# A change to a kernel

A Trainium2 kernel in raw Bass. Each change is traced through the code before it is run; then its result is given, and at the end why.

## The kernel

This version passes the check below.

~~~python
import concourse.bass as bass
from concourse import mybir
from contextlib import ExitStack
import numpy as np
P = 128
FEATURES = 27
DIM = 128
DENSE = 16
MACRO = 2 * P
N_ONE_HOT = 11
GROUP = 4
def feature_order(table_rows):
    one_hot = sorted(range(len(table_rows)), key=lambda f: (table_rows[f], f))[:N_ONE_HOT]
    return [f for f in range(len(table_rows)) if f not in one_hot], one_hot
def pair_blocks():
    return [(1, 0, 8, 0, 8, 8), (1, 0, 16, 0, 8, 16), (1, 0, 24, 0, 2, 24), (3, 8, 4, 0, 4, 4), (6, 4, 2, 0, 2, 2),
            (13, 2, 1, 0, 1, 1), (26, 1, 0, 0, 1, 1)]
def pair_rows(order):
    rows = []
    for count, step, r0, c0, height, width in pair_blocks():
        for b in range(count):
            for r in range(height):
                for c in range(width):
                    j, i = order[b * step + r0 + r + 1], order[b * step + c0 + c]
                    rows.append(max(i, j) * (max(i, j) - 1) // 2 + min(i, j))
    assert sorted(rows) == list(range(FEATURES * (FEATURES - 1) // 2))
    return rows
def build(nc, dense_t, index_t, ids_t, tables, w1, b1, w2, b2, w3, out):
    f32, f32r, i32 = mybir.dt.float32, mybir.dt.float32r, mybir.dt.int32
    ALU, ACT = mybir.AluOpType, mybir.ActivationFunctionType
    gathered, one_hot = feature_order([t.shape[0] for t in tables])
    NG, NO = len(gathered), len(one_hot)
    MACROS = ids_t.shape[0]
    LAST = MACROS - 1
    TILES = 2 * MACROS
    ROWS_P = 125
    CHUNKS = [tables[f].shape[0] // ROWS_P for f in one_hot]
    WIDTHS = sorted(set(CHUNKS))
    HID1, HID2 = w2.shape
    NJ = FEATURES - 1
    BLOCK = 32
    QUADS = P // 4
    BANK = 512
    QB = QUADS // 2
    PAIRS = FEATURES * NJ // 2
    KC = 3
    K_PAIRS = PAIRS - 2 * P
    K_LAST = K_PAIRS + DENSE + 1
    N1, N2 = HID1 // P, HID2 // P
    TG = NG // GROUP
    RING = 2 * TG
    SLOTS = 3
    OHR = 8
    BANKS = 4
    GROUPS = [(k, 2) for k in range(0, NO - 1, 2)] + [(NO - 1, 1)]
    STEPS = [(k, n, c) for k, n in GROUPS for c in range(CHUNKS[k])]
    OPM = len(STEPS)
    FIRST_STEP = [STEPS.index((k, n, 0)) for k, n in GROUPS] + [OPM]
    assert NG == TG * GROUP and all(CHUNKS[k] == CHUNKS[k + n - 1] for k, n in GROUPS)
    assert all(tables[f].shape[0] == ROWS_P * c for f, c in zip(one_hot, CHUNKS)) and N2 == 2
    STAGE = [k % 4 for k in range(NO - 1)] + [3]
    STAGE_USE = [STAGE[:k].count(STAGE[k]) for k in range(NO)]
    bank_uses = [("look", 0, g) for g in range(4)]
    for m in range(MACROS):
        bank_uses += [("turn", 2 * m, g) for g in range(TG)] + [("look", m, 4), ("look", m, 5)]
        bank_uses += [("look", m + 1, g) for g in (0, 1) if m < LAST]
        bank_uses += [("turn", 2 * m + 1, g) for g in range(TG)]
        bank_uses += [("look", m + 1, g) for g in (2, 3) if m < LAST]
    use_of = {u: i for i, u in enumerate(bank_uses)}
    ctx = ExitStack()
    with ctx:
        def sb(name, shape, dt=f32):
            return ctx.enter_context(nc.sbuf_tensor(name, shape, dt))
        def sem(name):
            return ctx.enter_context(nc.semaphore(name))
        ident = sb("ident", [P, P])
        row_ids = {w: sb(f"row_ids{w}", [P, w]) for w in WIDTHS}
        table_hi = [sb(f"table_hi{k}", [P, CHUNKS[k], DIM], f32r) for k in range(NO)]
        table_lo = [sb(f"table_lo{k}", [P, CHUNKS[k], DIM], f32r) for k in range(NO)]
        index = sb("index", [P, TILES * NG], i32)
        rows = [sb(f"rows{r}", [P, GROUP * DIM]) for r in range(RING)]
        id_rows = sb("id_rows", [P, NO, MACRO], i32)
        hot = [sb(f"hot{s}", [P, 2, MACRO], f32r) for s in range(OHR)]
        emb = [sb(f"emb{s}", [P, QUADS, 4, FEATURES]) for s in range(SLOTS)]
        byj = sb("byj", [P, 2, NJ, BLOCK])
        feats = sb("feats", [P, 2, PAIRS])
        feats_t = sb("feats_t", [P, KC, MACRO])
        w1_sb = sb("w1_sb", [P, KC, HID1])
        w2_sb = sb("w2_sb", [P, N1, HID2])
        b2_sb = sb("b2_sb", [P, N2])
        w3_sb = sb("w3_sb", [P, N2])
        h1 = sb("h1", [P, N1, MACRO])
        h2 = sb("h2", [P, N2, MACRO])
        ones = sb("ones", [P, 1])
        weighed_h2 = sb("weighed_h2", [P, MACRO])
        y_row = sb("y_row", [1, MACRO])
        late_emb = emb[2][:, :, :, :].rearrange("p q s f -> p (q s f)")
        late_byj = byj[:, :, :, :].rearrange("p h j i -> p (h j i)")
        def stage(k):
            w = CHUNKS[k]
            free = late_byj[:, 0:w * DIM] if STAGE[k] == 3 else late_emb[:, STAGE[k] * 1024:STAGE[k] * 1024 + w * DIM]
            return free.rearrange("p (c d) -> p c d", c=w)
        look = [ctx.enter_context(nc.psum_tensor(f"look{i}", [P, BANK], f32)) for i in range(BANKS)]
        prod = ctx.enter_context(nc.psum_tensor("prod", [P, 2, BANK], f32))
        mlp = [ctx.enter_context(nc.psum_tensor(f"mlp{i}", [P, BANK], f32)) for i in range(2)]
        tail_banks = [[mlp[1], mlp[0], mlp[0], mlp[1]], [look[0], look[1], look[2], look[3]]]
        zeroed = sem("zeroed")
        consts_made = sem("consts_made")
        pads_set = sem("pads_set")
        weights_in = sem("weights_in")
        stage_in = [sem(f"stage_in{s}") for s in range(4)]
        hi_made = sem("hi_made")
        lo_made = sem("lo_made")
        index_in = sem("index_in")
        rows_in = [sem(f"rows_in{r}") for r in range(RING)]
        ids_in = [sem(f"ids_in{g}") for g in range(len(GROUPS))]
        hot_made = sem("hot_made")
        hot_used = sem("hot_used")
        turned_rows = sem("turned_rows")
        look_read = sem("look_read")
        prod_full = sem("prod_full")
        blocks_turned = sem("blocks_turned")
        pairs_packed = sem("pairs_packed")
        dense_in = sem("dense_in")
        turned_full, turned_read = sem("turned_full"), sem("turned_read")
        l1_full, l1_read = sem("l1_full"), sem("l1_read")
        l2_full, l2_read = sem("l2_full"), sem("l2_read")
        h2_half_weighed = sem("h2_half_weighed")
        h2_weighed = sem("h2_weighed")
        l3_full, l3_read = sem("l3_full"), sem("l3_read")
        y_out = sem("y_out")
        N_WEIGHTS = KC + 4
        block = ctx.enter_context(nc.Block())
        @block.sync
        def _(sp):
            def load_table(k):
                if STAGE_USE[k] > 0:
                    before = max(x for x in range(k) if STAGE[x] == STAGE[k])
                    sp.wait_ge(lo_made, before + 1)
                rows_of = tables[one_hot[k]].rearrange("(p c) d -> p c d", c=CHUNKS[k])
                for lo, hi in ((0, 112), (112, ROWS_P)):
                    sp.dma_start(stage(k)[lo:hi, :, :], rows_of[lo:hi, :, :]).then_inc(stage_in[STAGE[k]], 16)
            def load_ids(m, g):
                k, n = GROUPS[g]
                if m > 0:
                    sp.wait_ge(hot_made, (m - 1) * OPM + FIRST_STEP[g + 1])
                sp.dma_start(id_rows[:, k:k + n, :],
                             ids_t[m:m + 1, k:k + n, :].broadcast_to([P, n, MACRO])).then_inc(ids_in[g], 16)
            def load_weights():
                for c in range(KC):
                    n = P if c < KC - 1 else K_LAST - 1
                    sp.dma_start(w1_sb[0:n, c, :], w1[c * P:c * P + n, :]).then_inc(weights_in, 16)
                sp.dma_start(w1_sb[K_LAST - 1:K_LAST, KC - 1, :], b1).then_inc(weights_in, 16)
                sp.dma_start(w2_sb[:, :, :], w2.rearrange("(c p) n -> p c n", p=P)).then_inc(weights_in, 16)
                sp.dma_start(b2_sb[:, :], b2).then_inc(weights_in, 16)
                sp.dma_start(w3_sb[:, :], w3).then_inc(weights_in, 16)
            def store_y(u):
                sp.wait_ge(l3_read, u + 1)
                sp.dma_start(out[u * MACRO:(u + 1) * MACRO, :].rearrange("b o -> o b"),
                             y_row[0:1, :]).then_inc(y_out, 16)
            def store_last_y(h):
                sp.wait_ge(l3_read, LAST + h + 1)
                at = LAST * MACRO + h * P
                sp.dma_start(out[at:at + P, :].rearrange("b o -> o b"),
                             y_row[0:1, h * P:(h + 1) * P]).then_inc(y_out, 16)
            load_table(0)
            load_ids(0, 0)
            load_table(1)
            load_table(2)
            load_table(3)
            load_ids(0, 1)
            load_ids(0, 2)
            for k in range(4, NO):
                load_table(k)
                if k in (4, 6, 8):
                    load_ids(0, k // 2 + 1)
            load_weights()
            for m in range(1, MACROS):
                for g in range(len(GROUPS)):
                    load_ids(m, g)
                if m >= 3:
                    store_y(m - 3)
            store_y(LAST - 2)
            store_y(LAST - 1)
            store_last_y(0)
            store_last_y(1)
            sp.wait_ge(y_out, 16 * (MACROS + 1))
        @block.gpsimd
        def _(pool):
            nc.gpsimd.memset(ident[:, :], 0.0).then_inc(zeroed, 1)
            for w in WIDTHS:
                nc.gpsimd.iota(row_ids[w][:, :], pattern=[[1, w]], base=0, channel_multiplier=w,
                               allow_small_or_imprecise_dtypes=True).then_inc(consts_made, 1)
            pool.wait_ge(zeroed, 1)
            nc.gpsimd.affine_select(out=ident[:, :], in_=ident[:, :], compare_op=ALU.not_equal, fill=1.0,
                                    base=0, pattern=[[-1, P]], channel_multiplier=1).then_inc(consts_made, 1)
            pool.wait_ge(index_in, 16)
            for t in range(TILES):
                for g in range(TG):
                    r = (t * TG + g) % RING
                    if t >= 2:
                        pool.wait_ge(turned_rows, (t - 2) * TG + g + 1)
                    for i in range(GROUP):
                        f = gathered[g * GROUP + i]
                        at = t * NG + g * GROUP + i
                        nc.gpsimd.indirect_dma_start(
                            out=rows[r][:, i * DIM:(i + 1) * DIM], out_offset=None, in_=tables[f],
                            in_offset=bass.IndirectOffsetOnAxis(ap=index[:, at:at + 1], axis=0),
                        ).then_inc(rows_in[r], 16)
        @block.tensor
        def _(pe):
            pe.wait_ge(consts_made, len(WIDTHS) + 1)
            pe.wait_ge(pads_set, 3)
            def open_bank(use):
                i = use_of[use]
                if i >= BANKS:
                    pe.wait_ge(look_read, i - BANKS + 1)
                return look[i % BANKS]
            def turn_rows(t, first=0, last=TG):
                for g in range(first, last):
                    r = (t * TG + g) % RING
                    bank = open_bank(("turn", t, g))
                    pe.wait_ge(rows_in[r], 16 * GROUP * ((t * TG + g) // RING + 1))
                    for i in range(GROUP):
                        done = nc.tensor.transpose(bank[:, i * P:(i + 1) * P], rows[r][:, i * DIM:(i + 1) * DIM],
                                                   ident[:, :])
                    done.then_inc(turned_rows, 1)
            def look_up(m, g, t=None, quads=()):
                k, n = GROUPS[g]
                bank = open_bank(("look", m, g))
                if m == 0:
                    pe.wait_ge(lo_made, k + n)
                for c in range(CHUNKS[k]):
                    x = m * OPM + FIRST_STEP[g] + c
                    pe.wait_ge(hot_made, x + 1)
                    for i in range(n):
                        seen = hot[x % OHR][0:ROWS_P, i, :]
                        half = bank[:, i * MACRO:(i + 1) * MACRO]
                        nc.tensor.matmul(half, table_hi[k + i][0:ROWS_P, c, :], seen,
                                         start=(c == 0 and i == 0), stop=False, skip_group_check=True)
                        last = nc.tensor.matmul(half, table_lo[k + i][0:ROWS_P, c, :], seen,
                                                start=False, stop=(c == CHUNKS[k] - 1), skip_group_check=True)
                    last.then_inc(hot_used, 1)
                    if quads and quads[c + 1] > quads[c]:
                        products(t, quads[c], quads[c + 1])
            def products(t, lo, hi):
                if lo == 0:
                    pe.wait_ge(look_read, max(use_of["turn", t, TG - 1], use_of["look", t // 2, 5]) + 1)
                    if t > 0:
                        pe.wait_ge(blocks_turned, t)
                e = emb[t % SLOTS]
                for q in range(lo, hi):
                    bank = prod[:, q // QB, 0:NJ * QB].rearrange("p (j q) -> p j q", q=QB)
                    for s in range(4):
                        last = nc.tensor.matmul(bank[BLOCK * s:BLOCK * s + NJ, :, q % QB],
                                                e[:, q, s, 0:NJ], e[:, q, s, 1:FEATURES],
                                                start=True, stop=True, tile_position=(0, BLOCK * s))
                if hi == QUADS:
                    last.then_inc(prod_full, 1)
            def turn_chunk(c, h, bank, at):
                n = P if c < KC - 1 else K_PAIRS
                return nc.tensor.transpose(bank[0:n, at:at + P], feats[:, h, c * P:c * P + n], ident[:, :])
            def layer1_units(bank, at, n, lo, hi):
                for c in range(KC):
                    k = P if c < KC - 1 else K_LAST
                    done = nc.tensor.matmul(bank[:, at:at + hi - lo], w1_sb[0:k, c, n * P:(n + 1) * P],
                                            feats_t[0:k, c, lo:hi], start=(c == 0), stop=(c == KC - 1))
                return done
            def layer2_units(bank, at, n, lo, hi):
                for c in range(N1):
                    done = nc.tensor.matmul(bank[:, at:at + hi - lo], w2_sb[:, c, n * P:(n + 1) * P],
                                            h1[:, c, lo:hi], start=(c == 0), stop=(c == N1 - 1))
                return done
            def turn_feats(u):
                pe.wait_ge(pairs_packed, u + 1)
                if u > 0:
                    pe.wait_ge(l2_read, u)
                for c in (0, 1):
                    for h in range(2):
                        last = turn_chunk(c, h, mlp[0], c * MACRO + h * P)
                last.then_inc(turned_full, 1)
                if u > 0:
                    pe.wait_ge(l3_read, u)
                for h in range(2):
                    last = turn_chunk(2, h, mlp[1], h * P)
                last.then_inc(turned_full, 1)
            def layer1(u):
                pe.wait_ge(turned_read, u * 2 + 2)
                pe.wait_ge(dense_in, u * 16 + 16)
                if u == 0:
                    pe.wait_ge(weights_in, 16 * N_WEIGHTS)
                for n in range(N1):
                    last = layer1_units(mlp[n // 2], (n % 2) * MACRO, n, 0, MACRO)
                    if n % 2 == 1:
                        last.then_inc(l1_full, 1)
            def layer2(u):
                pe.wait_ge(l1_read, u * 2 + 2)
                for n in range(N2):
                    last = layer2_units(mlp[0], n * MACRO, n, 0, MACRO)
                last.then_inc(l2_full, 1)
            def layer3(u):
                pe.wait_ge(h2_weighed, u + 1)
                nc.tensor.matmul(mlp[1][0:1, 0:MACRO], ones[:, :], weighed_h2[:, :],
                                 start=True, stop=True).then_inc(l3_full, 1)
            def turn_tail(h):
                pe.wait_ge(pairs_packed, LAST + h + 1)
                for c in range(KC):
                    last = turn_chunk(c, h, tail_banks[h][0], c * P)
                last.then_inc(turned_full, 1)
            def layer1_tail(h):
                pe.wait_ge(turned_read, LAST * 2 + h + 1)
                if h == 0:
                    pe.wait_ge(dense_in, LAST * 16 + 16)
                    pe.wait_ge(l2_read, LAST)
                for n in range(N1):
                    last = layer1_units(tail_banks[h][1], n * P, n, h * P, (h + 1) * P)
                last.then_inc(l1_full, 1)
            def layer2_tail(h):
                pe.wait_ge(l1_read, LAST * 2 + h + 1)
                for n in range(N2):
                    last = layer2_units(tail_banks[h][2], n * P, n, h * P, (h + 1) * P)
                last.then_inc(l2_full, 1)
            def layer3_tail(h):
                pe.wait_ge(l2_read, LAST + h + 1)
                if h == 0:
                    pe.wait_ge(l3_read, LAST)
                for c in range(N2):
                    last = nc.tensor.matmul(tail_banks[h][3][0:1, 0:P], w3_sb[:, c:c + 1], h2[:, c, h * P:(h + 1) * P],
                                            start=(c == 0), stop=(c == N2 - 1))
                last.then_inc(l3_full, 1)
            FIRST_QUADS = (0, 0, 0, 0, 0, 4, 8, 12, 16)
            THEN_QUADS = (16, 18, 20, 22, 24, 26, 28, 30, 32)
            def macro(m):
                turn_rows(2 * m)
                look_up(m, 4)
                look_up(m, 5)
                if m > 1:
                    layer3(m - 2)
                if m < LAST:
                    look_up(m + 1, 0, 2 * m, FIRST_QUADS)
                if m > 0:
                    turn_feats(m - 1)
                if m < LAST:
                    look_up(m + 1, 1, 2 * m, THEN_QUADS)
                else:
                    products(2 * m, 0, QUADS)
                if m > 0:
                    layer1(m - 1)
                if m < LAST:
                    turn_rows(2 * m + 1)
                if m > 0:
                    layer2(m - 1)
                if m < LAST:
                    look_up(m + 1, 2, 2 * m + 1, FIRST_QUADS)
                    look_up(m + 1, 3, 2 * m + 1, THEN_QUADS)
            for g in range(4):
                look_up(0, g)
            for m in range(MACROS):
                macro(m)
            turn_rows(TILES - 1, 0, TG - 1)
            turn_tail(0)
            layer1_tail(0)
            layer3(LAST - 1)
            layer2_tail(0)
            turn_rows(TILES - 1, TG - 1, TG)
            layer3_tail(0)
            products(TILES - 1, 0, QUADS)
            turn_tail(1)
            layer1_tail(1)
            layer2_tail(1)
            layer3_tail(1)
        @block.scalar
        def _(act):
            def load_dense(u):
                if u > 0:
                    act.wait_ge(l1_full, u * 2)
                act.dma_start(feats_t[K_PAIRS:K_PAIRS + DENSE, KC - 1, :],
                              dense_t[:, u * MACRO:(u + 1) * MACRO]).then_inc(dense_in, 16)
            def round_table(k):
                act.wait_ge(stage_in[STAGE[k]], 32 * (STAGE_USE[k] + 1))
                nc.scalar.copy(table_hi[k][0:ROWS_P, :, :], stage(k)[0:ROWS_P, :, :]).then_inc(hi_made, 1)
            def copy_turned(t, first=0, last=TG):
                for g in range(first, last):
                    act.wait_ge(turned_rows, t * TG + g + 1)
                    nc.scalar.copy(emb[t % SLOTS][:, :, :, g * GROUP:(g + 1) * GROUP].rearrange("p q s f -> p f s q"),
                                   look[use_of["turn", t, g] % BANKS][:, :].rearrange("p (f s q) -> p f s q", s=4, q=QUADS)
                                   ).then_inc(look_read, 1)
            def copy_looked_up(m, g):
                k, n = GROUPS[g]
                act.wait_ge(hot_used, m * OPM + FIRST_STEP[g + 1])
                bank = look[use_of["look", m, g] % BANKS][:, 0:n * MACRO].rearrange("p (f b) -> p f b", f=n)
                for h in range(2):
                    done = nc.scalar.copy(
                        emb[(2 * m + h) % SLOTS][:, :, :, NG + k:NG + k + n].rearrange("p q s f -> p f s q"),
                        bank[:, :, h * P:(h + 1) * P].rearrange("p f (s q) -> p f s q", s=4))
                done.then_inc(look_read, 1)
            def relu1(u):
                for i in range(2):
                    act.wait_ge(l1_full, u * 2 + i + 1)
                    nc.scalar.activation(h1[:, 2 * i:2 * i + 2, :].rearrange("p n b -> p (n b)"),
                                         mlp[i][:, :], ACT.Relu).then_inc(l1_read, 1)
            def relu2(u):
                act.wait_ge(l2_full, u + 1)
                if u > 0:
                    act.wait_ge(h2_weighed, u)
                else:
                    act.wait_ge(weights_in, 16 * N_WEIGHTS)
                for n in range(N2):
                    done = nc.scalar.activation(h2[:, n, :], mlp[0][:, n * MACRO:(n + 1) * MACRO], ACT.Relu,
                                                bias=b2_sb[:, n:n + 1])
                done.then_inc(l2_read, 1)
            def relu1_tail(h):
                act.wait_ge(l1_full, LAST * 2 + h + 1)
                nc.scalar.activation(h1[:, :, h * P:(h + 1) * P],
                                     tail_banks[h][1][:, :].rearrange("p (n b) -> p n b", n=N1),
                                     ACT.Relu).then_inc(l1_read, 1)
            def relu2_tail(h):
                act.wait_ge(h2_weighed, LAST)
                act.wait_ge(l2_full, LAST + h + 1)
                for n in range(N2):
                    done = nc.scalar.activation(h2[:, n, h * P:(h + 1) * P], tail_banks[h][2][:, n * P:(n + 1) * P],
                                                ACT.Relu, bias=b2_sb[:, n:n + 1])
                done.then_inc(l2_read, 1)
            def macro(m):
                copy_turned(2 * m)
                copy_looked_up(m, 4)
                copy_looked_up(m, 5)
                if m < LAST:
                    act.wait_ge(prod_full, 2 * m + 1)
                    copy_looked_up(m + 1, 0)
                    copy_looked_up(m + 1, 1)
                if m > 0:
                    relu1(m - 1)
                    load_dense(m)
                if m < LAST:
                    copy_turned(2 * m + 1)
                if m > 0:
                    relu2(m - 1)
                if m < LAST:
                    copy_looked_up(m + 1, 2)
                    copy_looked_up(m + 1, 3)
            act.dma_start(index[:, :], index_t).then_inc(index_in, 16)
            act.wait_ge(pads_set, 3)
            load_dense(0)
            for k in range(4):
                round_table(k)
            for g in range(4):
                round_table(2 * g + 4)
                if 2 * g + 5 < NO:
                    round_table(2 * g + 5)
                copy_looked_up(0, g)
            for m in range(MACROS):
                macro(m)
            copy_turned(TILES - 1, 0, TG - 1)
            relu1_tail(0)
            relu2_tail(0)
            copy_turned(TILES - 1, TG - 1, TG)
            relu1_tail(1)
            relu2_tail(1)
        @block.vector
        def _(dve):
            nc.vector.memset(prod[:, :, :], 0.0).then_inc(pads_set, 1)
            nc.vector.memset(feats_t[96:P, KC - 1, :], 1.0).then_inc(pads_set, 1)
            nc.vector.memset(ones[:, :], 1.0).then_inc(pads_set, 1)
            dve.wait_ge(consts_made, len(WIDTHS) + 1)
            def make_rest(k):
                dve.wait_ge(hi_made, k + 1)
                nc.vector.tensor_tensor(table_lo[k][0:ROWS_P, :, :], stage(k)[0:ROWS_P, :, :],
                                        table_hi[k][0:ROWS_P, :, :].bitcast(f32), ALU.subtract).then_inc(lo_made, 1)
            def make_hot(m, g, first=0, last=None):
                k, n = GROUPS[g]
                if first == 0:
                    dve.wait_ge(ids_in[g], 16 * (m + 1))
                for c in range(first, CHUNKS[k] if last is None else last):
                    x = m * OPM + FIRST_STEP[g] + c
                    if x >= OHR:
                        dve.wait_ge(hot_used, x - OHR + 1)
                    nc.vector.tensor_scalar(hot[x % OHR][0:ROWS_P, 0:n, :], id_rows[0:ROWS_P, k:k + n, :],
                                            row_ids[CHUNKS[k]][0:ROWS_P, c:c + 1], None, ALU.is_equal
                                            ).then_inc(hot_made, 1)
            def copy_feats_t(u):
                dve.wait_ge(turned_full, u * 2 + 1)
                nc.vector.tensor_copy(feats_t[:, 0:2, :].rearrange("p c b -> p (c b)"), mlp[0][:, :]).then_inc(turned_read, 1)
                dve.wait_ge(turned_full, u * 2 + 2)
                nc.vector.tensor_copy(feats_t[0:K_PAIRS, 2, :], mlp[1][0:K_PAIRS, 0:MACRO]).then_inc(turned_read, 1)
            def copy_tail(h):
                dve.wait_ge(turned_full, LAST * 2 + h + 1)
                bank = tail_banks[h][0]
                nc.vector.tensor_copy(feats_t[:, 0:2, h * P:(h + 1) * P],
                                      bank[:, 0:2 * P].rearrange("p (c b) -> p c b", c=2))
                nc.vector.tensor_copy(feats_t[0:K_PAIRS, 2, h * P:(h + 1) * P],
                                      bank[0:K_PAIRS, 2 * P:3 * P]).then_inc(turned_read, 1)
            def turn_blocks(t):
                dve.wait_ge(prod_full, t + 1)
                if t >= 2:
                    dve.wait_ge(pairs_packed, t // 2)
                nc.vector.transpose(byj[:, t % 2, :, :],
                                    prod[:, :, 0:NJ * QB].rearrange("p b (j q) -> p j b q", q=QB)
                                    ).then_inc(blocks_turned, 1)
            def pack_pairs(m, lo, hi):
                dve.wait_ge(blocks_turned, 2 * m + hi)
                if m > 0:
                    dve.wait_ge(turned_full, 2 * m)
                cells = byj[:, lo:hi, :, :].rearrange("p h j i -> p h (j i)")
                to = 0
                for count, step, r0, c0, height, width in pair_blocks():
                    at, size = r0 * BLOCK + c0, count * height * width
                    if count == 1:
                        part = byj[:, lo:hi, r0:r0 + height, c0:c0 + width]
                        packed = feats[:, lo:hi, to:to + size].rearrange("p h (r c) -> p h r c", r=height)
                    elif height == 1:
                        part = cells[:, :, at:NJ * BLOCK:step * (BLOCK + 1)]
                        packed = feats[:, lo:hi, to:to + size]
                    else:
                        span = step * (BLOCK + 1)
                        part = cells[:, :, 0:count * span].rearrange("p h (b x) -> p h b x", x=span)
                        part = part[:, :, :, r0 * BLOCK:(r0 + height) * BLOCK]
                        part = part.rearrange("p h b (r i) -> p h b r i", i=BLOCK)[:, :, :, :, c0:c0 + width]
                        packed = feats[:, lo:hi, to:to + size].rearrange("p h (b r c) -> p h b r c", b=count, r=height)
                    done = nc.vector.tensor_copy(packed, part)
                    to += size
                done.then_inc(pairs_packed, 1)
            def weigh_h2(u):
                dve.wait_ge(l2_read, u + 1)
                if u > 0:
                    dve.wait_ge(l3_full, u)
                nc.vector.tensor_scalar(weighed_h2[:, :], h2[:, 0, :], w3_sb[:, 0:1], None, ALU.mult
                                        ).then_inc(h2_half_weighed, 1)
                dve.wait_ge(h2_half_weighed, u + 1)
                nc.vector.scalar_tensor_tensor(weighed_h2[:, :], h2[:, 1, :], w3_sb[:, 1:2], weighed_h2[:, :],
                                               ALU.mult, ALU.add).then_inc(h2_weighed, 1)
            def copy_y(u):
                dve.wait_ge(l3_full, u + 1)
                if u > 0:
                    dve.wait_ge(y_out, u * 16)
                nc.vector.tensor_copy(y_row[0:1, :], mlp[1][0:1, 0:MACRO]).then_inc(l3_read, 1)
            def copy_tail_y(h):
                dve.wait_ge(l3_full, LAST + h + 1)
                if h == 0:
                    dve.wait_ge(y_out, LAST * 16)
                nc.vector.tensor_copy(y_row[0:1, h * P:(h + 1) * P], tail_banks[h][3][0:1, 0:P]).then_inc(l3_read, 1)
            def macro(m):
                make_hot(m, 4, 6)
                make_hot(m, 5)
                if m > 0:
                    pack_pairs(m - 1, 0, 2)
                if m > 1:
                    copy_y(m - 2)
                if m == LAST:
                    return
                make_hot(m + 1, 0)
                make_hot(m + 1, 1, 0, 4)
                if m > 0:
                    copy_feats_t(m - 1)
                make_hot(m + 1, 1, 4)
                make_hot(m + 1, 2, 0, 6)
                turn_blocks(2 * m)
                make_hot(m + 1, 2, 6)
                make_hot(m + 1, 3, 0, 4)
                if m > 0:
                    weigh_h2(m - 1)
                make_hot(m + 1, 3, 4)
                make_hot(m + 1, 4, 0, 6)
                turn_blocks(2 * m + 1)
            for g in range(4):
                make_rest(2 * g)
                make_rest(2 * g + 1)
                make_hot(0, g)
            for k in range(8, NO):
                make_rest(k)
            make_hot(0, 4, 0, 6)
            for m in range(MACROS):
                macro(m)
            copy_feats_t(LAST - 1)
            turn_blocks(TILES - 2)
            pack_pairs(LAST, 0, 1)
            copy_tail(0)
            weigh_h2(LAST - 1)
            copy_y(LAST - 1)
            copy_tail_y(0)
            turn_blocks(TILES - 1)
            pack_pairs(LAST, 1, 2)
            copy_tail(1)
            copy_tail_y(1)
def kernel(**inputs):
    import concourse.bacc as bacc
    from concourse.bass_utils import run_bass_kernel_spmd
    nc = bacc.Bacc("TRN2", target_bir_lowering=False, num_devices=1)
    arrays = {}
    def give(name, array):
        array = np.ascontiguousarray(array)
        arrays[f"in_{name}"] = array
        return nc.dram_tensor(f"in_{name}", array.shape, mybir.dt.from_np(array.dtype), kind="ExternalInput").ap()
    tables = [np.asarray(inputs[f"tbl_{f}"]) for f in range(FEATURES)]
    gathered, one_hot = feature_order([t.shape[0] for t in tables])
    w1 = np.asarray(inputs["W_top1"])
    pairs = FEATURES * (FEATURES - 1) // 2
    rows = pair_rows(gathered + one_hot) + list(range(pairs, w1.shape[0]))
    ids = np.asarray(inputs["ids"])
    out = nc.dram_tensor("out_0", (ids.shape[0], 1), mybir.dt.float32, kind="ExternalOutput").ap()
    ids_t = ids[:, one_hot].reshape(-1, MACRO, len(one_hot)).transpose(0, 2, 1)
    index_t = ids[:, gathered].reshape(-1, P, len(gathered)).transpose(1, 0, 2).reshape(P, -1)
    build(nc, give("dense_t", np.asarray(inputs["dense_ctx"]).T), give("index_t", index_t), give("ids_t", ids_t),
          [give(f"tbl_{f}", t) for f, t in enumerate(tables)],
          give("w1", w1[rows]), give("b1", np.asarray(inputs["b_top1"]).reshape(1, -1)),
          give("w2", inputs["W_top2"]), give("b2", np.asarray(inputs["b_top2"]).reshape(-1, P).T),
          give("w3", np.asarray(inputs["W_top3"]).reshape(-1, P).T), out)
    return run_bass_kernel_spmd(nc, [arrays], core_ids=[0]).results[0]["out_0"]
~~~

## The check

Each version is built for the chip and then run in the instruction-level simulator with its race detector on. The run must end, and the outputs must be finite and agree with the reference within bounds. A version can fail by a data race, a semaphore race, a deadlock, NaN or inf, wrong values, a read of memory that it has not written, or a refusal by the build. The simulator fills memory that was never written with NaN and refuses most reads of bytes that still belong to an earlier tile. The race detector takes semaphore waits and drains, with what follows from them, as order. Queue order serves between TensorE's matmuls and transposes, except in the row-tile case below; on another engine it does not order a compute instruction's write after an earlier compute instruction's read, whatever the distance. It also counts as data races, when nothing orders them, two engines on one PSUM bank and 32-partition quadrant, reads included; two matmuls from different row tiles of one tiling mode into one bank and quadrant; and two Pool instructions in which different Q7 cores both read or both write the same 16 partitions, the cores being counted from each operand's start partition. A wait on an engine's compute instruction covers its earlier compute instructions. Most reads of SBUF or PSUM bytes last written under another tensor's name are refused, padding included.

## Change 1, to the kernel above

~~~diff
--- before.py
+++ after.py
@@ -9,6 +9,8 @@
 MACRO = 2 * P
 N_ONE_HOT = 11
 GROUP = 4
+ID_RUNS = 3
+HOT_W = MACRO + 2
 def feature_order(table_rows):
     one_hot = sorted(range(len(table_rows)), key=lambda f: (table_rows[f], f))[:N_ONE_HOT]
     return [f for f in range(len(table_rows)) if f not in one_hot], one_hot
@@ -79,8 +81,8 @@
         table_lo = [sb(f"table_lo{k}", [P, CHUNKS[k], DIM], f32r) for k in range(NO)]
         index = sb("index", [P, TILES * NG], i32)
         rows = [sb(f"rows{r}", [P, GROUP * DIM]) for r in range(RING)]
-        id_rows = sb("id_rows", [P, NO, MACRO], i32)
-        hot = [sb(f"hot{s}", [P, 2, MACRO], f32r) for s in range(OHR)]
+        id_rows = [sb(f"id_rows{g}", [P, ID_RUNS, n * HOT_W // ID_RUNS + 2], i32) for g, (k, n) in enumerate(GROUPS)]
+        hot = [sb(f"hot{s}", [P, 2 * HOT_W], f32r) for s in range(OHR)]
         emb = [sb(f"emb{s}", [P, QUADS, 4, FEATURES]) for s in range(SLOTS)]
         byj = sb("byj", [P, 2, NJ, BLOCK])
         feats = sb("feats", [P, 2, PAIRS])
@@ -144,8 +146,9 @@
                 k, n = GROUPS[g]
                 if m > 0:
                     sp.wait_ge(hot_made, (m - 1) * OPM + FIRST_STEP[g + 1])
-                sp.dma_start(id_rows[:, k:k + n, :],
-                             ids_t[m:m + 1, k:k + n, :].broadcast_to([P, n, MACRO])).then_inc(ids_in[g], 16)
+                width = n * HOT_W // ID_RUNS
+                ids = ids_t[m:m + 1, k * HOT_W:(k + n) * HOT_W].rearrange("o (a b) -> o a b", a=ID_RUNS)
+                sp.dma_start(id_rows[g][:, :, 0:width], ids.broadcast_to([P, ID_RUNS, width])).then_inc(ids_in[g], 16)
             def load_weights():
                 for c in range(KC):
                     n = P if c < KC - 1 else K_LAST - 1
@@ -234,7 +237,7 @@
                     x = m * OPM + FIRST_STEP[g] + c
                     pe.wait_ge(hot_made, x + 1)
                     for i in range(n):
-                        seen = hot[x % OHR][0:ROWS_P, i, :]
+                        seen = hot[x % OHR][0:ROWS_P, i * MACRO:(i + 1) * MACRO]
                         half = bank[:, i * MACRO:(i + 1) * MACRO]
                         nc.tensor.matmul(half, table_hi[k + i][0:ROWS_P, c, :], seen,
                                          start=(c == 0 and i == 0), stop=False, skip_group_check=True)
@@ -475,7 +478,9 @@
                     x = m * OPM + FIRST_STEP[g] + c
                     if x >= OHR:
                         dve.wait_ge(hot_used, x - OHR + 1)
-                    nc.vector.tensor_scalar(hot[x % OHR][0:ROWS_P, 0:n, :], id_rows[0:ROWS_P, k:k + n, :],
+                    width = n * HOT_W // ID_RUNS
+                    nc.vector.tensor_scalar(hot[x % OHR][0:ROWS_P, 0:n * HOT_W].rearrange("p (a b) -> p a b", a=ID_RUNS),
+                                            id_rows[g][0:ROWS_P, :, 0:width],
                                             row_ids[CHUNKS[k]][0:ROWS_P, c:c + 1], None, ALU.is_equal
                                             ).then_inc(hot_made, 1)
             def copy_feats_t(u):
@@ -599,6 +604,10 @@
     ids = np.asarray(inputs["ids"])
     out = nc.dram_tensor("out_0", (ids.shape[0], 1), mybir.dt.float32, kind="ExternalOutput").ap()
     ids_t = ids[:, one_hot].reshape(-1, MACRO, len(one_hot)).transpose(0, 2, 1)
+    pads = np.zeros((len(ids_t), 2 * (HOT_W - MACRO)), ids.dtype)
+    ids_t = np.concatenate([x for k in range(0, N_ONE_HOT, 2) for x in
+                            (ids_t[:, k:k + 2].reshape(len(ids_t), -1), pads[:, :len(ids_t[0, k:k + 2]) * (HOT_W - MACRO)])],
+                           axis=1)
     index_t = ids[:, gathered].reshape(-1, P, len(gathered)).transpose(1, 0, 2).reshape(P, -1)
     build(nc, give("dense_t", np.asarray(inputs["dense_ctx"]).T), give("index_t", index_t), give("ids_t", ids_t),
           [give(f"tbl_{f}", t) for f, t in enumerate(tables)],
~~~

### Trace

1. The hunks in the diff's order.
- Constants: `ID_RUNS = 3`, `HOT_W = MACRO + 2` = 258.
- Buffers: `id_rows` turns from one [128, 11, 256] tensor into six, one per group, shaped `[P, ID_RUNS, n * HOT_W // ID_RUNS + 2]`. Each `hot[s]` turns from [P, 2, 256] into [P, 516].
- `load_ids`: a new source slice, split in three runs, broadcast into `id_rows[g][:, :, 0:width]`.
- `look_up`: `seen` is now a flat column slice.
- `make_hot`: new output and input views of `tensor_scalar`.
- `kernel`: `ids_t` becomes two-dimensional, with pads after each group.
No semaphore, wait or PSUM bank changes.

2. Shapes. `GROUPS` is (0,2), (2,2), (4,2), (6,2), (8,2), (10,1). For n=2, 2*258/3 = 172 exactly, so `id_rows0..4` are [128, 3, 174]. For n=1, 258/3 = 86 and `id_rows5` is [128, 3, 88]. No division truncates. `id_rows` is made after `GROUPS` exists, and the comprehension's `k, n` stay local to it.

3. Does the host layout agree with the offsets that `load_ids` uses? The old `ids_t` is (MACROS, 11, 256). The list comprehension visits k = 0, 2, 4, 6, 8, 10, and `ids_t` in it is still the old array, because the assignment follows the concatenation. For k=0, `ids_t[:, 0:2].reshape(MACROS, -1)` gives 512 columns. `len(ids_t[0, 0:2])` is 2, so 4 pad columns follow: 516. For k=10 the slice has one row: 256 columns and 2 pads, 258. `pads` has 4 columns, enough for both. Group k starts at (k/2)*516 = k*258, which is `k * HOT_W`; k=10 starts at 2580 and ends at 2838 = 11*258, the whole width. `pads` uses `ids.dtype`, so the dtype does not move. `MACROS = ids_t.shape[0]` still reads the macro count.

4. The DMA. For m=0, g=0 the source is `[0:1, 0:516]`, rearranged to [1, 3, 172] and broadcast to [128, 3, 172]. The destination `id_rows[0][:, :, 0:172]` has the same shape, row step 174. For g=5 both are [128, 3, 86]. Run a, column b holds group element 172a+b (86a+b for g=5). The SBUF side takes partitions from dim 0, and its later dims stay inside the row: the last element is 2*174+171 = 519, below 522. The source step of 0 is only a repeated read, which the Trainium skill's DMA page allows. 128 partitions with three runs each is far below the descriptor limit. SP issues it, with no cast if ids are int32, as the earlier int32 tile also required.

5. Can a column be read unwritten? Columns 172 and 173 of each run (86 and 87 for g=5) are never written. `make_hot` reads `id_rows[g][0:ROWS_P, :, 0:width]`, with the same `width` formula, so the two gap columns stay outside. The host pads, zeros, do get written and read, so they compare as finite values.

6. The `tensor_scalar`. Output `hot[x % OHR][0:125, 0:516]` becomes [125, 3, 172], contiguous; input is [125, 3, 172] with step 174. Element 172a+b goes to flat column 172a+b. Feature 0 therefore lies in columns 0..255, feature 1 in 256..511, pads in 512..515. For n=1 the output is 0:258 as [125, 3, 86]: feature at 0..255, pads at 256..257. A boundary value: element 256 is run 1, column 84 on input and flat column 256 on output, feature 1's batch 0.

7. Is the operand legal? Two free dims, SBUF both sides, 4-byte elements, both starting at partition 0, fp32 scalar `row_ids` unchanged. An outer dim of 3 is odd; by the Trainium skill's Vector page the two-port mode asks for outer dims even, or odd and equal. If the contiguous output were folded to 516 while the input stays 3 by 172, the mode might not engage, which changes speed alone. Input and output are different tensors, so the half-split order cannot overwrite a source. The port lock against Pool is also time only.

8. The matmul read. `seen` is `hot[..][0:125, 0:256]` for i=0 and `[0:125, 256:512]` for i=1. Both have 256 unit-step f32r columns, as before, into `half` of 256 columns. Group 5 has n=1 and reads 0:256, inside the 258 just written; slot remnants from an older pair at 258..515 are not read. The pads never enter a product. The stationary tables remain unchanged, and the f32r producer is still the DVE instruction.

9. Reuse of `hot`. At x=8 slot 0 is rewritten after `dve.wait_ge(hot_used, 1)`, which follows step 0's last matmul; in the middle, x=50 waits for 43, covering x=42's readers. The write now also covers pad columns, which have no readers. Could two DVE writes to one slot lack an order? The earlier write was waited on by PE through `hot_made`, and PE's `hot_used` is waited on here, so the chain is complete.

10. Reuse of `id_rows[g]`. For m=1, g=0 SP waits `hot_made` ≥ `FIRST_STEP[1]`, which needs every group-0 instruction of macro 0. For g=5 it is `FIRST_STEP[6]` = OPM, all of them. For the last macro it is (LAST-1)*OPM + `FIRST_STEP[g+1]`. Writer to reader goes through `ids_in[g]` ≥ 16*(m+1). Only one DMA per `ids_in[g]` can be in flight, since the next waits on instructions that waited for the full 16*(m+1). Separate tensors share no bytes, so no new pair arises. SP's order of DMAs and waits is as before, so no cycle is added.

11. Space, per partition. `id_rows` was 11264 bytes; now 5*2088 + 1056 = 11496, plus 232. `hot` was 8*2048; now 8*2064, plus 128. Growth is 360 bytes. `CHUNKS` and the batch size are not printed. `FIRST_QUADS` and `THEN_QUADS` imply 8 chunks for tables 0..7. Taking 8 for all and 32 tiles: tables 90112, ident and row ids 544, index 2048, rows 16384, ids 11496, hot 16512, emb 41472, byj 6656, feats 2808, feats_t 3072, w1 6144 at HID1 512, w2 4096, h1 4096, h2 2048, weighed and y 2048, small ones 20. The sum is 209556 against about 212992 usable, 3436 spare. The exact sizes are unseen; only a base close to the limit would fail.

12. Weighing. No count, offset or wait was found to disagree. The riskiest new access is the three-run compare whose flat output must match the matmul's 256-column slices; it is closed by `ids_t[m:m+1, k * HOT_W:(k + n) * HOT_W]` with pads placed after both features rather than between them. The remaining doubt is the space total and an unseen builder rule. The forecast is a pass.

Verdict before the run: it passes the check (chance of passing: 93 in 100).

### Result

The version passed the check. It also gave the right result on a Trainium2 chip.

## Why change 1 passed

A near version failed with a data race:

~~~text
RaceCondition: Single-core race (core 0)
READ(id_rows0) without proper synchronization with prior op WRITE(id_rows0) which is DVE instruction #4, but this READ is only synchronized with DVE instructions through #3.
Prior Instruction I-6079 : DVE Memset out=[dt.int32@id_rows0_set+512:[[516, 128], [1, 4]]] mode=Const constant=0 
[cut]
~~~

From that version to this one (the hunks that bear on the fault; 3 others are left out):

~~~diff
--- before.py
+++ after.py
@@ -146,6 +147,7 @@
                 if m > 0:
                     sp.wait_ge(hot_made, (m - 1) * OPM + FIRST_STEP[g + 1])
-                sp.dma_start(id_rows[g][:, 0:n * MACRO].rearrange("p (f b) -> p f b", f=n),
-                             ids_t[m:m + 1, k:k + n, :].broadcast_to([P, n, MACRO])).then_inc(ids_in[g], 16)
+                width = n * HOT_W // ID_RUNS
+                ids = ids_t[m:m + 1, k * HOT_W:(k + n) * HOT_W].rearrange("o (a b) -> o a b", a=ID_RUNS)
+                sp.dma_start(id_rows[g][:, :, 0:width], ids.broadcast_to([P, ID_RUNS, width])).then_inc(ids_in[g], 16)
             def load_weights():
                 for c in range(KC):
@@ -464,6 +466,4 @@
             nc.vector.memset(feats_t[96:P, KC - 1, :], 1.0).then_inc(pads_set, 1)
             nc.vector.memset(ones[:, :], 1.0).then_inc(pads_set, 1)
-            for g, (k, n) in enumerate(GROUPS):
-                nc.vector.memset(id_rows[g][:, n * MACRO:n * HOT_W], 0)
             dve.wait_ge(consts_made, len(WIDTHS) + 1)
             def make_rest(k):
@@ -479,6 +479,7 @@
                     if x >= OHR:
                         dve.wait_ge(hot_used, x - OHR + 1)
-                    nc.vector.tensor_scalar(hot[x % OHR][0:ROWS_P, 0:n * HOT_W].rearrange("p (a b) -> p a b", a=3),
-                                            id_rows[g][0:ROWS_P, :],
+                    width = n * HOT_W // ID_RUNS
+                    nc.vector.tensor_scalar(hot[x % OHR][0:ROWS_P, 0:n * HOT_W].rearrange("p (a b) -> p a b", a=ID_RUNS),
+                                            id_rows[g][0:ROWS_P, :, 0:width],
                                             row_ids[CHUNKS[k]][0:ROWS_P, c:c + 1], None, ALU.is_equal
                                             ).then_inc(hot_made, 1)
@@ -604,4 +605,8 @@
     out = nc.dram_tensor("out_0", (ids.shape[0], 1), mybir.dt.float32, kind="ExternalOutput").ap()
     ids_t = ids[:, one_hot].reshape(-1, MACRO, len(one_hot)).transpose(0, 2, 1)
+    pads = np.zeros((len(ids_t), 2 * (HOT_W - MACRO)), ids.dtype)
+    ids_t = np.concatenate([x for k in range(0, N_ONE_HOT, 2) for x in
+                            (ids_t[:, k:k + 2].reshape(len(ids_t), -1), pads[:, :len(ids_t[0, k:k + 2]) * (HOT_W - MACRO)])],
+                           axis=1)
     index_t = ids[:, gathered].reshape(-1, P, len(gathered)).transpose(1, 0, 2).reshape(P, -1)
     build(nc, give("dense_t", np.asarray(inputs["dense_ctx"]).T), give("index_t", index_t), give("ids_t", ids_t),
~~~

The pads are the weak place. The compare covers 516 columns, four more than the 512 real ids of a pair, so some write must reach the extra columns and be ordered before the read.

Here the host appends the pads to `ids_t`. One DMA writes ids and pads into `id_rows[g][:, :, 0:width]`, with `.then_inc(ids_in[g], 16)`. `dve.wait_ge(ids_in[g], 16 * (m + 1))` stands before the compare, which reads exactly `0:width`. The two gap columns of each run stay unread.

The near version filled the pads with `nc.vector.memset(id_rows[g][:, n * MACRO:n * HOT_W], 0)`, without an increment. The message names that memset: `id_rows0`, offset 512, four columns, DVE instruction #4. The read is likely the first `tensor_scalar`. Its waits reach DVE only through #3: ACT waits for `pads_set` at 3, and `hi_made` carries that back. `ids_in` belongs to the DMA and says nothing of the memset.

The deciding rule is in the check and the message: only waits and drains order this write before a read on the same engine. The Trainium skill's Vector page agrees that a same-engine read after a write is not made safe by the DRAIN.

The trace in hindsight. The forecast was right. Steps 5 and 10 decided it: the pads arrive with the ids, the gap columns are unread, and `ids_in[g]` orders the one writer before the compare. The recounts hold: 5*516 + 258 = 2838, last element 519 below 522, x=50 waits for 43, growth 232 + 128 = 360 bytes, sum 209556, spare 3436.

Step 11 rests on unprinted sizes (8 chunks for all tables, 32 tiles, HID1 512); the result settles that the space suffices. Step 7 left the perf mode open; the result settles that the values are right, not which mode ran. The trace named no second fault.

To carry over. When an operand is widened over pad columns, find who writes the pads and which wait orders that write before the first read. A pad memset on the reading Vector engine without a wait or an explicit drain is a race, while pads carried by the already awaited DMA are covered.
